# Sharing the PSUM bank evacuation between ScalarE and VectorE over the middle tiles, with the bias staging buffers moved

A Trainium2 kernel in raw Bass, reviewed for correctness before it was run.

## The reference

~~~python
import numpy as np
import jax
import jax.numpy as jnp
def _softmax(x, axis=-1):
    return jax.nn.softmax(x, axis=axis)
def _gelu(x):
    return jax.nn.gelu(x, approximate=True)
def _silu(x):
    return jax.nn.silu(x)
def _sigmoid(x):
    return jax.nn.sigmoid(x)
def _layernorm(x, axis=-1, eps=1e-05):
    m = jnp.mean(x, axis=axis, keepdims=True)
    v = jnp.var(x, axis=axis, keepdims=True)
    return (x - m) / jnp.sqrt(v + eps)
def _scatter_add(tgt, idx, src, axis=0):
    return tgt.at[idx].add(src)
def _segment_sum(src, seg, n):
    return jax.ops.segment_sum(src, seg, n)
kernel_name = 'mk_rec_standalone_d1_rec_r8_a6f00c'
def setup_inputs(seed: int=0):
    np.random.seed(seed)
    _w = jnp.asarray
    def _rec_inputs():
        import jax
        import jax.numpy as jnp
        _rk = jax.random.key(seed)
        r_sequence_ids = jax.random.randint(jax.random.fold_in(_rk, 1), (1024, 200), 35, 109962, jnp.int32)
        return r_sequence_ids
    r_sequence_ids = _rec_inputs()
    def _L0_rec_setup():
        import jax, jax.numpy as jnp
        import numpy as np
        N_ITEMS = 12500
        HIDDEN = 512
        BATCH = 64
        SEQ = 200
        key = jax.random.key(seed)
        k1, k2, k3 = jax.random.split(key, 3)
        sequence_ids = jax.random.randint(k1, (BATCH, SEQ), 0, 13750, dtype=jnp.int64 if jax.config.jax_enable_x64 else jnp.int32)
        emb_table = jax.random.normal(k2, (N_ITEMS, HIDDEN), dtype=jnp.float32) * 0.02
        proj_w = jax.random.normal(k3, (HIDDEN, N_ITEMS), dtype=jnp.float32) * 0.02
        proj_b = jnp.zeros((N_ITEMS,), dtype=jnp.float32)
        return {'sequence_ids': sequence_ids, 'emb_table': emb_table, 'proj_w': proj_w, 'proj_b': proj_b}
    _L0_rec_all = _L0_rec_setup()
    _L0_rec_in = {k: v for k, v in _L0_rec_all.items() if k in ('emb_table', 'proj_w', 'proj_b')}
    del _L0_rec_all
    return {'r_sequence_ids': r_sequence_ids, 'L0_rec_emb_table': _L0_rec_in['emb_table'], 'L0_rec_proj_w': _L0_rec_in['proj_w'], 'L0_rec_proj_b': _L0_rec_in['proj_b']}
def reference(r_sequence_ids, L0_rec_emb_table, L0_rec_proj_w, L0_rec_proj_b):
    import jax
    import jax.numpy as jnp
    def _L0_rec_ref(sequence_ids, emb_table, proj_w, proj_b):
        import jax, jax.numpy as jnp
        import numpy as np
        N_ITEMS = 12500
        HIDDEN = 512
        BATCH = 64
        SEQ = 200
        valid = sequence_ids < emb_table.shape[0]
        safe_ids = jnp.where(valid, sequence_ids, 0)
        seq_emb = emb_table[safe_ids]
        seq_emb = seq_emb * valid[..., None].astype(seq_emb.dtype)
        denom = jnp.maximum(valid.sum(axis=1, keepdims=True).astype(seq_emb.dtype), 1.0)
        user_repr = seq_emb.sum(axis=1) / denom
        logits = user_repr @ proj_w + proj_b
        return logits
    y = _L0_rec_ref(r_sequence_ids, L0_rec_emb_table, L0_rec_proj_w, L0_rec_proj_b)
    return y
_drawn_inputs = setup_inputs
def setup_inputs(seed=0):
    import zlib
    import numpy as np
    out = dict(_drawn_inputs(seed))
    spreads = {'L0_rec_proj_b': (0.0, 0.1)}
    factors = {'L0_rec_emb_table': 2.918, 'L0_rec_proj_w': 2.914}
    for name, (base, spread) in spreads.items():
        noise = np.random.default_rng([zlib.crc32(name.encode()), seed]).standard_normal(out[name].shape)
        drawn = base * np.exp(spread * noise) if base else spread * noise
        out[name] = jnp.asarray(drawn.astype(out[name].dtype))
    for name, factor in factors.items():
        out[name] = (out[name] * factor).astype(out[name].dtype)
    return out
~~~

## The kernel before

This version passed the check below.

~~~python
import concourse.bass as bass
from concourse import mybir
from contextlib import ExitStack
def mean_embedding_projection(nc, ids, table, proj, bias, out, FAST=26,
                              JOIN=(0, 10, 14, 17, 20, 22, 24, 26)):
    F32, F32R, BF16 = mybir.dt.float32, mybir.dt.float32r, mybir.dt.bfloat16
    I32, U32 = mybir.dt.int32, mybir.dt.uint32
    ALU, ACT, AX = mybir.AluOpType, mybir.ActivationFunctionType, mybir.AxisListType
    P = 128
    USERS, SEQ = ids.shape
    ITEMS, HID = table.shape
    TILES = USERS // P
    K = HID // P
    TOP = 8
    BW = 500
    NB = ITEMS // BW
    BACK = 1
    TURNS = TOP // BACK
    ROUNDS = 5
    SORTED = ROUNDS * TOP
    REST = SORTED - FAST
    REST_AT = 14
    LISTED = -(-FAST // TOP) * TOP
    RAW, SPLIT, BIAS, ROWS, PLACED, BANKS = 2, 5, 4, 12, 2, 6
    CH = 2
    ON_PE, DIAGS = ((0, FAST), (18, FAST), (24, FAST)), 4
    RAW_MORE, MORE_LOADS = 2, 16
    EARLY_TILES, EARLY_MORE = 5, 0
    PART_AT = (0, 32, 64)
    BIAS_ROWS = PART_AT[-1] + NB
    COLS = FAST * TILES
    GROUP, STAGE = 1, 12
    AGAIN = LISTED - FAST
    MORE = -(-(SEQ - FAST) // TOP)
    KEY_OPS = 4
    SORT_OPS = KEY_OPS + 2 * ROUNDS
    SORT_NEXT, SELECT_NEXT = (1, 5, 9, 13, 17), 19
    TURN_AHEAD, MEAN_AHEAD, REST_AHEAD, SUM_AHEAD = 1, 3, 3, 3
    RAW_AT, PARTS_AT = 2, 3
    VALUES, PLACE, TOTALS, BEFORE = P, P + REST, 2 * P, 2 * P + 2 * TILES
    assert NB * BW == ITEMS and FAST % CH == 0 and ROWS % CH == 0 and STAGE * GROUP * BW >= TILES * SEQ
    assert len(SORT_NEXT) == ROUNDS and PLACE < TOTALS
    assert NB <= PART_AT[1] and BIAS_ROWS <= P
    start = [max(0, q - (SPLIT - 1)) if t else 0 for t, q in enumerate(JOIN)]
    LOADS = start[-1] + NB
    steps = []
    for q in range(LOADS):
        for t in range(1, TILES):
            if JOIN[t] == q:
                steps += [(x, t, 1) for x in range(start[t], q)]
        here = [t for t in range(TILES) if JOIN[t] <= q < start[t] + NB]
        steps.append((q, here[0], len(here)))
    units = [(q, first + m) for q, first, n in steps for m in range(n)]
    UNITS = len(units)
    assert UNITS == TILES * NB
    first_unit = [min(r for r, (x, _) in enumerate(units) if x == q) for q in range(LOADS)]
    last_unit = [max(r for r, (x, _) in enumerate(units) if x == q) for q in range(LOADS)]
    joined = [min(r for r, (_, x) in enumerate(units) if x == t) for t in range(TILES)]
    stores, at = [], 0
    for q, first, n in steps:
        for m in range(0, n, GROUP):
            stores.append((at + m, q, first + m, min(GROUP, n - m)))
        at += n
    EARLY = joined[EARLY_TILES] + EARLY_MORE
    assert all(not r < EARLY < r + n for r, _, _, n in stores)
    late = sorted({q for q, _ in units[EARLY:]})
    late_first = [min(r for r, (x, _) in enumerate(units) if x == q and r >= EARLY) for q in late]
    late_last = [max(r for r, (x, _) in enumerate(units) if x == q) for q in late]
    pe_columns = [range(*ON_PE[t]) if t < len(ON_PE) else range(0) for t in range(TILES)]
    by_pe = [j in pe_columns[t] for t in range(TILES) for j in range(FAST)]
    nth = [sum(by_pe[x] == by_pe[c] for x in range(c)) for c in range(COLS)]
    dve_last = [max((c for c in range(FAST * t, FAST * (t + 1)) if not by_pe[c]), default=None) for t in range(TILES)]
    assert all(at % CH == 0 for pair in ON_PE for at in pair)
    def column_due(c):
        t, j = divmod(c, FAST)
        if by_pe[c]:
            return joined[t] - 2 - (FAST - 1 - j) // 3
        begin, end = joined[t - 1] - 2 if t > 1 else 0, joined[t] - SUM_AHEAD
        return begin + (end - begin) * j // (dve_last[t] - FAST * t)
    raw_slot = [q % (RAW + RAW_MORE) if q < MORE_LOADS else q % RAW for q in range(LOADS)]
    raw_turn = [sum(raw_slot[x] == raw_slot[q] for x in range(q + 1)) for q in range(LOADS)]
    raw_last = [max((x for x in range(q) if raw_slot[x] == raw_slot[q]), default=None) for q in range(LOADS)]
    assert MORE_LOADS < JOIN[TILES // 2]
    split_due = [None] * SPLIT + [min(last_unit[q - SPLIT] + 1, first_unit[q] - 1) for q in range(SPLIT, LOADS)]
    w_view = proj.rearrange("(k p) n -> p k n", p=P)
    out_view = out.rearrange("(m p) n -> p m n", p=P)
    ids_view = ids.rearrange("(m p) s -> p m s", p=P)
    bias_view = bias.rearrange("(b n) -> b n", n=BW)
    ctx = ExitStack()
    with ctx:
        def sb(name, shape, dt):
            return ctx.enter_context(nc.sbuf_tensor(name, shape, dt))
        def sem(name):
            return ctx.enter_context(nc.semaphore(name))
        ids_sb = sb("ids_sb", [P, TILES, SEQ], I32)
        shift = sb("shift", [P, SEQ], F32)
        key = sb("key", [P, SEQ], F32)
        top = sb("top", [P, TILES, SORTED], F32)
        index = sb("index", [P, TILES, SORTED], U32)
        count = sb("count", [P, TILES], F32)
        count1 = sb("count1", [P, TILES], F32)
        inv_count = sb("inv_count", [P, TILES], F32)
        limit = sb("limit", [P, MORE], I32)
        ones = sb("ones", [P, 1], F32)
        zero = sb("zero", [P, 1], F32)
        hit = sb("hit", [1, TILES, MORE], F32)
        rounds_f = sb("rounds_f", [1, 2 * TILES], F32)
        need = sb("need", [1, 2 * TILES], I32)
        many = sb("many", [P, 2 * TILES], BF16)
        fits = sb("fits", [P, TILES], F32)
        misses = sb("misses", [P, TILES], F32)
        rest = sb("rest", [P, TILES], BF16)
        before = sb("before", [P, TILES], F32)
        through = sb("through", [P, TILES], F32)
        ones_b = sb("ones_b", [P, P], BF16)
        earlier = sb("earlier", [P, P], BF16)
        slot_col = sb("slot_col", [P, 1], I32)
        slots = sb("slots", [P, P], F32)
        own_slot = sb("own_slot", [P, 1], F32)
        select = sb("select", [P, P], F32)
        mask = sb("mask", [P, TILES, FAST], F32)
        diag = sb("diag", [P, DIAGS, P], F32)
        pick = sb("pick", [BIAS_ROWS, NB], BF16)
        placed = sb("placed", [P, PLACED, P], F32)
        rank = sb("rank", [P, 1], F32)
        chosen = sb("chosen", [P, REST], F32)
        value = sb("value", [P, 1], F32)
        rest_index = sb("rest_index", [P, TILES], U32)
        rest_rows = sb("rest_rows", [P, HID], F32)
        rest_mean = sb("rest_mean", [P, HID], F32)
        rows = sb("rows", [P, ROWS, HID], F32)
        mean = sb("mean", [P, HID], F32)
        ident = sb("ident", [P, P], F32)
        with ExitStack() as over_means:
            raw_more = []
            for part in ("hi", "lo"):
                over_means.enter_context(nc.sbuf_tensor(f"before_raw_{part}", [P, TILES // 2, K * P], F32))
                raw_more.append(over_means.enter_context(nc.sbuf_tensor(f"raw_at_{part}", [P, K, BW], F32)))
                over_means.enter_context(nc.sbuf_tensor(f"behind_raw_{part}", [P, TILES // 2 * K * P - K * BW], F32))
        mean_hi = sb("mean_hi", [P, TILES, K * P], F32R)
        mean_lo = sb("mean_lo", [P, TILES, K * P], F32R)
        fb_key = sb("fb_key", [P, SEQ + AGAIN], F32)
        fb_top = sb("fb_top", [P, TOP], F32)
        fb_index = sb("fb_index", [P, TOP], U32)
        fb_rows = sb("fb_rows", [P, BACK, HID], F32)
        w_raw = sb("w_raw", [P, RAW, K, BW], F32)
        with ExitStack() as over_halves:
            last_halves = []
            for part in ("hi", "lo"):
                over_halves.enter_context(nc.sbuf_tensor(f"before_diags_{part}", [P, SPLIT - 1, K, BW], F32))
                last_halves.append(over_halves.enter_context(nc.sbuf_tensor(f"diags_at_{part}", [P, K * BW], F32)))
        w_hi = sb("w_hi", [P, SPLIT, K, BW], F32R)
        w_lo = sb("w_lo", [P, SPLIT, K, BW], F32R)
        bias_sb = sb("bias_sb", [P, BIAS, BW], F32)
        stage = sb("stage", [P, STAGE, GROUP, BW], F32)
        slot_row = diag[:, 0].bitcast(I32)
        first_diags = [half[:, P * i:P * (i + 1)] for half in last_halves for i in range(K * BW // P)]
        start_area = stage[:].rearrange("p g m n -> p (g m n)")
        valid = start_area[:, 0:TILES * SEQ].rearrange("p (t s) -> p t s", t=TILES)
        over = start_area[:, TILES * SEQ:TILES * (SEQ + MORE)].rearrange("p (t r) -> p t r", t=TILES)
        bias_raw = bias_sb[0:BIAS_ROWS, RAW_AT]
        bias_parts = bias_sb[0:BIAS_ROWS, PARTS_AT].bitcast(BF16)[:, 0:BW]
        acc = ctx.enter_context(nc.psum_tensor("acc", [P, BANKS, 512], F32))
        turned = ctx.enter_context(nc.psum_tensor("turned", [P, K * P], F32))
        sums = ctx.enter_context(nc.psum_tensor("sums", [P, HID], F32))
        overs = sums[0:1]
        first_list = acc[:, BANKS - 1]
        s_ids0 = sem("first_ids_loaded")
        s_ids = sem("ids_loaded")
        s_const = sem("constants_set")
        s_ident = sem("identity_built")
        s_sort = sem("sort_steps")
        s_index = sem("index_ready")
        s_totals = sem("totals_summed")
        s_before = sem("places_summed")
        s_select = sem("select_steps")
        s_listed = sem("rests_listed")
        s_placed = sem("places_ready")
        s_slot = sem("slot_steps")
        s_rest_index = sem("rest_index_ready")
        s_rest_zeroed = sem("rest_rows_zeroed")
        s_rest_rows = sem("rest_rows_gathered")
        s_rest = sem("rests_summed")
        s_rest_mean = sem("rest_means_ready")
        s_count = sem("count_steps")
        s_overs = sem("overs_summed")
        s_need = sem("needs_ready")
        s_zeroed = sem("rows_zeroed")
        s_rows = [sem(f"rows_gathered{i}") for i in range(ROWS)]
        s_added = sem("columns_added_by_tensor")
        s_summed = sem("columns_summed")
        s_cleared = sem("sums_cleared")
        s_mean = sem("means_ready")
        s_turned = sem("means_turned")
        s_mean_hi = sem("mean_hi_ready")
        s_mean_lo = sem("mean_lo_ready")
        s_fb = [sem(f"branch_steps{t}") for t in range(TILES)]
        s_fb_go = sem("branch_index_ready")
        s_fb_rows = sem("branch_rows_gathered")
        s_pool_passed = sem("pool_passed")
        s_dve_passed = sem("dve_passed")
        s_raw = [sem(f"w_loaded{i}") for i in range(RAW + RAW_MORE)]
        s_bias = [sem(f"bias_loaded{i}") for i in range(BIAS)]
        s_w_hi = sem("w_hi_ready")
        s_w_lo = sem("w_lo_ready")
        s_product = sem("products_done")
        s_moved_early = sem("banks_freed_early")
        s_moved = sem("banks_freed")
        s_masks = sem("masks_ready")
        s_diag = sem("diagonals_ready")
        s_bias_zero = sem("bias_rows_zeroed")
        s_bias_raw = sem("bias_rows_loaded")
        s_bias_hi = sem("bias_high_ready")
        s_bias_parts = sem("bias_split_steps")
        s_pick = sem("pick_steps")
        s_stored = [sem(f"stored{i}") for i in range(STAGE)]
        block = ctx.enter_context(nc.Block())
        def further(engine, t):
            return engine.value_load(need[0:1, t + TILES:t + TILES + 1], min_val=0, max_val=MORE)
        def further_before(engine, t):
            return engine.value_load(need[0:1, t:t + 1], min_val=0, max_val=MORE * TILES)
        def wait_moved(engine, n):
            if n <= EARLY:
                engine.wait_ge(s_moved_early, n)
            else:
                engine.wait_ge(s_moved, n - EARLY)
        def wait_used(engine, c):
            engine.wait_ge(s_added if by_pe[c] else s_summed, nth[c] + 1)
        def raw(q):
            return w_raw[:, raw_slot[q]] if raw_slot[q] < RAW else raw_more[raw_slot[q] - RAW][:]
        def diagonal_of(c):
            return first_diags[c] if c < FAST else diag[:, nth[c] % DIAGS]
        def list_of(t):
            return turned if t else first_list
        @block.sync
        def _(sp):
            def load_w(q):
                if raw_last[q] is not None:
                    sp.wait_ge(s_w_lo, raw_last[q] + 1)
                sp.dma_start(raw(q), w_view[:, :, bass.ts(q % NB, BW)]).then_inc(s_raw[raw_slot[q]], 16)
            def load_bias(i):
                if i == PARTS_AT:
                    sp.wait_ge(s_product, EARLY)
                elif i >= BIAS:
                    sp.wait_ge(s_moved, late_last[i - BIAS] + 1 - EARLY)
                sp.dma_start(bias_sb[:, i % BIAS], bias_view[late[i] % NB:late[i] % NB + 1].to_broadcast([P, BW])).then_inc(
                    s_bias[i % BIAS], 16)
            def store(g):
                r, q, first, n = stores[g]
                wait_moved(sp, r + n)
                sp.dma_start(out_view[:, first:first + n, bass.ts(q % NB, BW)],
                             stage[:, g % STAGE, 0:n]).then_inc(s_stored[g % STAGE], 16)
            sp.dma_start(ids_sb[:, 0], ids_view[:, 0]).then_inc(s_ids0, 16)
            sp.dma_start(ids_sb[:, 1:], ids_view[:, 1:]).then_inc(s_ids, 16)
            for q in range(RAW):
                load_w(q)
            sp.wait_ge(s_bias_zero, 1)
            for at in PART_AT:
                sp.dma_start(bias_raw[at:at + NB], bias_view).then_inc(s_bias_raw, 16)
            first_loads = [q for q in range(LOADS) if raw_last[q] is None or raw_last[q] < SPLIT]
            for q in first_loads[RAW:]:
                load_w(q)
            sp.wait_ge(s_bias_parts, 3)
            for r in range(UNITS):
                for g in range(len(stores)):
                    if stores[g][0] + stores[g][3] - 1 == r:
                        store(g)
                for q in range(len(first_loads), LOADS):
                    if split_due[raw_last[q]] == r:
                        load_w(q)
                for i in range(len(late)):
                    if r == (joined[EARLY_TILES - 1] if i < PARTS_AT else EARLY if i == PARTS_AT else late_last[i - BIAS]):
                        load_bias(i)
            for i in range(STAGE):
                sp.wait_ge(s_stored[i], 16 * len(range(i, len(stores), STAGE)))
        @block.gpsimd
        def _(pool):
            def alone():
                pool.sem_inc(s_pool_passed, 1)
            pool.memset(ident[:], 0.0).then_inc(s_ident, 1)
            pool.wait_ge(s_ident, 1)
            pool.affine_select(out=ident[:], in_=ident[:], compare_op=ALU.not_equal, fill=1.0, base=0,
                               pattern=[[-1, P]], channel_multiplier=1).then_inc(s_ident, 1)
            pool.iota(limit[:], pattern=[[TOP, MORE]], base=FAST, channel_multiplier=0).then_inc(s_ident, 1)
            pool.iota(slot_row, pattern=[[1, P]], base=0, channel_multiplier=0).then_inc(s_ident, 1)
            pool.iota(slot_col[:], pattern=[[1, 1]], base=0, channel_multiplier=1).then_inc(s_ident, 1)
            pool.memset(ones_b[:], 1.0).then_inc(s_ident, 1)
            pool.wait_ge(s_ident, 6)
            pool.affine_select(out=earlier[:], in_=ones_b[:], compare_op=ALU.is_ge, fill=0.0, base=-1,
                               pattern=[[1, P]], channel_multiplier=-1).then_inc(s_ident, 1)
            def gather(dst, column):
                return pool.indirect_dma_start(
                    out=dst, out_offset=None, in_=table,
                    in_offset=bass.IndirectOffsetOnAxis(ap=column, axis=0),
                    bounds_check=ITEMS - 1, oob_is_err=False)
            for t in range(TILES):
                for j in range(FAST):
                    c = FAST * t + j
                    if j == REST_AT:
                        pool.wait_ge(s_rest_index, t + 1)
                        if t:
                            pool.wait_ge(s_rest, t)
                        else:
                            pool.wait_ge(s_rest_zeroed, 1)
                        alone()
                        gather(rest_rows[:], rest_index[:, t:t + 1]).then_inc(s_rest_rows, 16)
                    if j % TOP == 0:
                        pool.wait_ge(s_index, ROUNDS * t + j // TOP + 1)
                    if c % CH == 0:
                        if c < ROWS:
                            pool.wait_ge(s_zeroed, c // CH + 1)
                        else:
                            wait_used(pool, c - ROWS + CH - 1)
                        alone()
                    elif j % TOP == 0:
                        alone()
                    gather(rows[:, c % ROWS], index[:, t, j:j + 1]).then_inc(s_rows[c % ROWS], 16)
                pool.wait_ge(s_need, 1)
                rounds = further(pool, t)
                with pool.If(rounds > 0):
                    rounds_before = further_before(pool, t)
                    with pool.Fori(0, rounds) as r:
                        for turn in range(TURNS):
                            pool.wait_ge(s_fb_go, TURNS * (rounds_before + r) + (turn + 1))
                            alone()
                            for c in range(BACK):
                                gather(fb_rows[:, c], fb_index[:, BACK * turn + c:BACK * turn + c + 1]).then_inc(
                                    s_fb_rows, 16)
        @block.scalar
        def _(act):
            def clear(g):
                nc.scalar.activation(rows[:, CH * g:CH * (g + 1)].rearrange("p c d -> p (c d)"),
                                     zero[:, 0:1].to_broadcast([P, CH * HID]), ACT.Copy).then_inc(s_zeroed, 1)
            def diagonal(c):
                if nth[c] >= len(pe_columns[0]) + DIAGS:
                    act.wait_ge(s_added, nth[c] - DIAGS + 1)
                t, j = divmod(c, FAST)
                nc.scalar.activation(diagonal_of(c), ident[:], ACT.Copy, scale=mask[:, t, j:j + 1]).then_inc(s_diag, 1)
            def move_out(r):
                g = max(x for x in range(len(stores)) if stores[x][0] <= r)
                if r == stores[g][0] and g >= STAGE:
                    act.wait_ge(s_stored[g % STAGE], 16 * (g // STAGE))
                act.wait_ge(s_product, r + 1)
                nc.scalar.activation(stage[:, g % STAGE, r - stores[g][0]], acc[:, r % BANKS, 0:BW],
                                     ACT.Copy).then_inc(s_moved_early, 1)
            def w_high(q):
                if q >= SPLIT:
                    act.wait_ge(s_product, last_unit[q - SPLIT] + 1)
                if q == SPLIT - 1:
                    act.wait_ge(s_added, len(pe_columns[0]))
                act.wait_ge(s_raw[raw_slot[q]], 16 * raw_turn[q])
                nc.scalar.activation(w_hi[:, q % SPLIT], raw(q), ACT.Copy).then_inc(s_w_hi, 1)
            def mean_high(t):
                act.wait_ge(s_turned, t + 1)
                if t == TILES // 2:
                    act.wait_ge(s_w_lo, MORE_LOADS)
                nc.scalar.activation(mean_hi[:, t], turned[:], ACT.Copy).then_inc(s_mean_hi, 1)
            def place(t):
                act.wait_ge(s_rest_index, t + 1)
                nc.scalar.activation(placed[:, t % PLACED], list_of(t)[:, 0:P], ACT.Copy).then_inc(s_placed, 1)
            def rest_share(t):
                if t < len(ON_PE):
                    act.wait_ge(s_added, sum(len(x) for x in pe_columns[0:t + 1]))
                act.wait_ge(s_rest, t + 1)
                nc.scalar.activation(rest_mean[:], turned[:], ACT.Copy,
                                     scale=inv_count[:, t:t + 1]).then_inc(s_rest_mean, 1)
            act.wait_ge(s_const, 1)
            for g in range(ROWS // CH):
                clear(g)
            nc.scalar.activation(rest_rows[:], zero[:, 0:1].to_broadcast([P, HID]), ACT.Copy).then_inc(s_rest_zeroed, 1)
            w_high(0)
            act.wait_ge(s_masks, 2)
            for c in pe_columns[0][0:8]:
                diagonal(c)
            act.wait_ge(s_bias_raw, 16 * len(PART_AT))
            nc.scalar.activation(bias_parts, bias_raw, ACT.Copy).then_inc(s_bias_hi, 1)
            for c in pe_columns[0][8:]:
                diagonal(c)
            place(0)
            w_high(1)
            w_high(2)
            w_high(3)
            rest_share(0)
            mean_high(0)
            w_high(4)
            for r in range(UNITS):
                if r in joined[:-1]:
                    place(joined.index(r) + 1)
                if r + TURN_AHEAD in joined[1:]:
                    mean_high(joined.index(r + TURN_AHEAD))
                for t in range(1, TILES):
                    if r + (2 if t < len(ON_PE) else REST_AHEAD) == joined[t]:
                        rest_share(t)
                for c in range(FAST, COLS):
                    if by_pe[c] and column_due(c) == r + 1:
                        diagonal(c)
                for q in range(SPLIT, LOADS):
                    if split_due[q] == r:
                        w_high(q)
                if r < EARLY:
                    move_out(r)
        @block.vector
        def _(dve):
            def alone():
                dve.sem_inc(s_dve_passed, 1)
            def keys(dst, t, step, at):
                dve.tensor_scalar(shift[:], ids_sb[:, t], 0.0, float(ITEMS), ALU.is_lt, ALU.mult).then_inc(step, 1)
                dve.wait_ge(step, at + 1)
                dve.tensor_tensor(dst, shift[:], ids_sb[:, t], ALU.add).then_inc(step, 1)
                dve.wait_ge(step, at + 2)
                dve.tensor_scalar(dst, dst, 0.0, -1.0, ALU.max, ALU.mult).then_inc(step, 1)
                dve.wait_ge(step, at + 3)
                dve.tensor_scalar(dst, dst, float(ITEMS), 0.0, ALU.add, ALU.max).then_inc(step, 1)
                dve.wait_ge(step, at + 4)
            def sort(t, r):
                at = SORT_OPS * t
                if r == 0:
                    keys(key[:], t, s_sort, at)
                eight = top[:, t, TOP * r:TOP * (r + 1)]
                dve.max(eight, key[:]).then_inc(s_sort, 1)
                dve.wait_ge(s_sort, at + KEY_OPS + 2 * r + 1)
                dve.tensor_scalar(index[:, t, TOP * r:TOP * (r + 1)], eight, -1.0, float(ITEMS),
                                  ALU.mult, ALU.add).then_inc(s_index, 1)
                dve.match_replace(key[:], eight, key[:], -1.0).then_inc(s_sort, 1)
                dve.wait_ge(s_sort, at + KEY_OPS + 2 * r + 2)
            def add_further(t):
                rounds = further(dve, t)
                with dve.If(rounds > 0):
                    rounds_before = further_before(dve, t)
                    keys(fb_key[:, 0:SEQ], t, s_fb[t], 0)
                    at = KEY_OPS
                    for r in range(LISTED // TOP):
                        dve.max(fb_top[:], fb_key[:, 0:SEQ]).then_inc(s_fb[t], 1)
                        dve.wait_ge(s_fb[t], at + 2 * r + 1)
                        dve.match_replace(fb_key[:, 0:SEQ], fb_top[:], fb_key[:, 0:SEQ], -1.0).then_inc(s_fb[t], 1)
                        dve.wait_ge(s_fb[t], at + 2 * r + 2)
                    at += 2 * (LISTED // TOP) + 1
                    dve.tensor_copy(fb_key[:, SEQ:], fb_top[:, TOP - AGAIN:]).then_inc(s_fb[t], 1)
                    dve.wait_ge(s_fb[t], at)
                    per_round = TOP + 2
                    with dve.Fori(0, rounds) as r:
                        step = per_round * r + at
                        dve.max(fb_top[:], fb_key[:]).then_inc(s_fb[t], 1)
                        dve.wait_ge(s_fb[t], step + 1)
                        alone()
                        dve.match_replace(fb_key[:], fb_top[:], fb_key[:], -1.0).then_inc(s_fb[t], 1)
                        dve.tensor_scalar(fb_index[:], fb_top[:], -1.0, float(ITEMS), ALU.mult, ALU.add)
                        for turn in range(TURNS):
                            dve.memset(fb_rows[:], 0.0).then_inc(s_fb_go, 1)
                            done = TURNS * (rounds_before + r) + (turn + 1)
                            dve.wait_ge(s_fb_rows, 16 * BACK * done)
                            for c in range(BACK):
                                dve.tensor_tensor(sums[:], sums[:], fb_rows[:, c], ALU.add).then_inc(s_fb[t], 1)
                                dve.wait_ge(s_fb[t], step + (2 + BACK * turn + c + 1))
                            alone()
            def add_column(c):
                t, j = divmod(c, FAST)
                dve.wait_ge(s_rows[c % ROWS], 16 * (c // ROWS + 1))
                if j == 0:
                    dve.wait_ge(s_mean, t)
                    dve.tensor_scalar(sums[:], rows[:, c % ROWS], mask[:, t, j:j + 1], None, ALU.mult).then_inc(s_summed, 1)
                else:
                    dve.wait_ge(s_summed, nth[c])
                    dve.scalar_tensor_tensor(sums[:], rows[:, c % ROWS], mask[:, t, j:j + 1], sums[:], ALU.mult,
                                             ALU.add).then_inc(s_summed, 1)
            def choose(t):
                if t:
                    dve.wait_ge(s_listed, t)
                dve.tensor_scalar(select[:], slots[:], through[:, t:t + 1], None, ALU.is_lt).then_inc(s_select, 1)
                dve.wait_ge(s_select, 2 * t + 1)
                dve.scalar_tensor_tensor(select[:], slots[:], before[:, t:t + 1], select[:], ALU.is_ge,
                                         ALU.mult).then_inc(s_select, 1)
            def fill_slots(t):
                dve.wait_ge(s_listed, t + 1)
                dve.tensor_scalar(rank[:], list_of(t)[:, PLACE:PLACE + 1], -1.0, own_slot[:], ALU.mult, ALU.add).then_inc(s_slot, 1)
                dve.wait_ge(s_slot, 3 * t + 1)
                dve.scalar_tensor_tensor(chosen[:], slots[:, 0:REST], rank[:], list_of(t)[:, VALUES:VALUES + REST],
                                         ALU.is_equal, ALU.mult).then_inc(s_slot, 1)
                dve.wait_ge(s_slot, 3 * t + 2)
                dve.tensor_reduce(value[:], chosen[:], AX.X, ALU.add).then_inc(s_slot, 1)
                dve.wait_ge(s_slot, 3 * t + 3)
                dve.tensor_scalar(rest_index[:, t:t + 1], value[:], -1.0, float(ITEMS),
                                  ALU.mult, ALU.add).then_inc(s_rest_index, 1)
            def sum_further(t):
                if t:
                    dve.wait_ge(s_summed, nth[dve_last[t]] + 1)
                else:
                    dve.memset(sums[:], 0.0).then_inc(s_cleared, 1)
                    dve.wait_ge(s_cleared, 1)
                add_further(t)
            def mean_of(t):
                if t:
                    dve.wait_ge(s_turned, t)
                dve.wait_ge(s_rest_mean, t + 1)
                dve.scalar_tensor_tensor(mean[:], sums[:], inv_count[:, t:t + 1], rest_mean[:], ALU.mult,
                                         ALU.add).then_inc(s_mean, 1)
            def mean_low(t):
                dve.wait_ge(s_mean_hi, t + 1)
                dve.tensor_tensor(mean_lo[:, t], turned[:], mean_hi[:, t].bitcast(F32), ALU.subtract).then_inc(
                    s_mean_lo, 1)
            def w_low(q):
                dve.wait_ge(s_w_hi, q + 1)
                half = K // 2
                dve.tensor_tensor(w_lo[:, q % SPLIT, 0:half], raw(q)[:, 0:half],
                                  w_hi[:, q % SPLIT, 0:half].bitcast(F32), ALU.subtract)
                dve.tensor_tensor(w_lo[:, q % SPLIT, half:], raw(q)[:, half:],
                                  w_hi[:, q % SPLIT, half:].bitcast(F32), ALU.subtract).then_inc(s_w_lo, 1)
            def move_out(r):
                q, _ = units[r]
                g = max(x for x in range(len(stores)) if stores[x][0] <= r)
                i = late.index(q)
                if r == late_first[i]:
                    dve.wait_ge(s_bias[i % BIAS], 16 * (i // BIAS + 1))
                if r == stores[g][0] and g >= STAGE:
                    dve.wait_ge(s_stored[g % STAGE], 16 * (g // STAGE))
                dve.wait_ge(s_product, r + 1)
                dve.tensor_tensor(stage[:, g % STAGE, r - stores[g][0]], acc[:, r % BANKS, 0:BW],
                                  bias_sb[:, i % BIAS], ALU.add).then_inc(s_moved, 1)
            dve.memset(zero[:], 0.0).then_inc(s_const, 1)
            dve.memset(ones[:], 1.0).then_inc(s_const, 1)
            dve.memset(bias_raw, 0.0).then_inc(s_bias_zero, 1)
            dve.wait_ge(s_ids0, 16)
            for r in range(ROUNDS):
                sort(0, r)
            dve.wait_ge(s_ids, 16)
            dve.tensor_scalar(valid, ids_sb[:], float(ITEMS), None, ALU.is_lt).then_inc(s_count, 1)
            dve.wait_ge(s_count, 1)
            dve.tensor_reduce(count[:], valid, AX.X, ALU.add).then_inc(s_count, 1)
            dve.wait_ge(s_count, 2)
            dve.tensor_scalar(many[:, 0:TILES], count[:], -float(FAST), 0.0, ALU.add, ALU.max).then_inc(s_count, 1)
            dve.tensor_scalar(many[:, TILES:], count[:], float(SORTED), None, ALU.is_gt).then_inc(s_count, 1)
            dve.tensor_scalar(count1[:], count[:], 1.0, None, ALU.max).then_inc(s_count, 1)
            dve.wait_ge(s_ident, 7)
            dve.tensor_tensor(over, count[:].rearrange("p (t o) -> p t o", o=1).to_broadcast([P, TILES, MORE]),
                              limit[:].rearrange("p (o r) -> p o r", o=1).to_broadcast([P, TILES, MORE]),
                              ALU.is_gt).then_inc(s_count, 1)
            dve.tensor_copy(slots[:], slot_row).then_inc(s_masks, 1)
            dve.wait_ge(s_masks, 1)
            dve.tensor_tensor(mask[:], count[:].rearrange("p (t o) -> p t o", o=1).to_broadcast([P, TILES, FAST]),
                              slots[:, 0:FAST].rearrange("p (o j) -> p o j", o=1).to_broadcast([P, TILES, FAST]),
                              ALU.is_gt).then_inc(s_masks, 1)
            dve.tensor_copy(own_slot[:], slot_col[:])
            dve.wait_ge(s_count, 5)
            dve.reciprocal(inv_count[:], count1[:]).then_inc(s_count, 1)
            dve.wait_ge(s_totals, 1)
            dve.tensor_scalar(misses[:], first_list[:, TOTALS + TILES:TOTALS + 2 * TILES], 0.5, None, ALU.is_lt).then_inc(s_count, 1)
            dve.wait_ge(s_count, 8)
            dve.scalar_tensor_tensor(fits[:], first_list[:, TOTALS:TOTALS + TILES], P + 0.5, misses[:], ALU.is_lt,
                                     ALU.mult).then_inc(s_count, 1)
            dve.wait_ge(s_count, 9)
            dve.tensor_tensor(rest[:], many[:, 0:TILES], fits[:], ALU.mult).then_inc(s_count, 1)
            dve.tensor_scalar(misses[:], fits[:], -1.0, 1.0, ALU.mult, ALU.add).then_inc(s_count, 1)
            dve.wait_ge(s_overs, 1)
            dve.tensor_scalar(hit[:].rearrange("o t r -> o (t r)"), overs[0:1, 0:TILES * MORE], 1.0, None,
                              ALU.min).then_inc(s_count, 1)
            dve.wait_ge(s_before, 1)
            dve.tensor_copy(before[:], first_list[:, BEFORE:BEFORE + TILES]).then_inc(s_count, 1)
            dve.wait_ge(s_count, 13)
            dve.tensor_tensor(through[:], before[:], rest[:], ALU.add).then_inc(s_count, 1)
            dve.wait_ge(s_count, 14)
            choose(0)
            dve.tensor_tensor(hit[:], hit[:], misses[0:1].rearrange("o (t r) -> o t r", r=1).to_broadcast([1, TILES, MORE]),
                              ALU.mult).then_inc(s_count, 1)
            fill_slots(0)
            low, lowest = (slice(at, at + NB) for at in PART_AT[1:])
            dve.tensor_tensor(pick[:], ident[0:BIAS_ROWS, 0:NB], ident[0:BIAS_ROWS, low], ALU.add).then_inc(s_pick, 1)
            dve.wait_ge(s_pick, 1)
            dve.tensor_tensor(pick[:], pick[:], ident[0:BIAS_ROWS, lowest], ALU.add).then_inc(s_pick, 1)
            dve.wait_ge(s_count, 15)
            dve.memset(rounds_f[:, 0:1], 0.0)
            for t in range(1, TILES):
                dve.tensor_reduce(rounds_f[:, t:t + 1], hit[:, 0:t].rearrange("o t r -> o (t r)"), AX.X, ALU.add)
            dve.tensor_reduce(rounds_f[:, TILES:], hit[:], AX.X, ALU.add).then_inc(s_count, 1)
            dve.wait_ge(s_count, 16)
            dve.tensor_copy(need[:], rounds_f[:]).then_inc(s_need, 1)
            dve.wait_ge(s_need, 1)
            for r in range(ROUNDS):
                sort(1, r)
            dve.wait_ge(s_bias_hi, 1)
            dve.tensor_tensor(bias_parts[low], bias_raw[low], bias_parts[low], ALU.subtract)
            dve.tensor_tensor(bias_raw[lowest], bias_raw[lowest], bias_parts[lowest], ALU.subtract).then_inc(s_bias_parts, 1)
            dve.wait_ge(s_bias_parts, 1)
            dve.tensor_copy(bias_parts[lowest], bias_raw[lowest]).then_inc(s_bias_parts, 1)
            dve.wait_ge(s_bias_parts, 2)
            dve.tensor_tensor(bias_parts[lowest], bias_raw[lowest], bias_parts[lowest], ALU.subtract).then_inc(
                s_bias_parts, 1)
            w_low(0)
            choose(1)
            w_low(1)
            sum_further(0)
            w_low(2)
            for r in range(ROUNDS):
                sort(2, r)
            mean_of(0)
            w_low(3)
            mean_low(0)
            for c in range(FAST, FAST + 4):
                add_column(c)
            fill_slots(1)
            w_low(4)
            for r in range(UNITS):
                if r >= EARLY:
                    move_out(r)
                if r and r in joined[:-1]:
                    fill_slots(joined.index(r) + 1)
                for q in range(SPLIT, LOADS):
                    if split_due[q] == r:
                        w_low(q)
                for t in range(1, len(ON_PE)):
                    if r + 2 == joined[t]:
                        mean_of(t)
                for c in range(FAST, COLS):
                    if not by_pe[c] and column_due(c) == r and c >= FAST + 4:
                        add_column(c)
                        t, j = divmod(c, FAST)
                        if 1 < t and t + 1 < TILES and j in SORT_NEXT:
                            sort(t + 1, SORT_NEXT.index(j))
                        if t + 1 < TILES and j == (SELECT_NEXT if t > 1 else 15):
                            choose(t + 1)
                for t in range(1, TILES):
                    if r + MEAN_AHEAD == joined[t]:
                        sum_further(t)
                        if t >= len(ON_PE):
                            mean_of(t)
                if r + TURN_AHEAD + 1 in joined[1:]:
                    mean_low(joined.index(r + TURN_AHEAD + 1))
        @block.tensor
        def _(pe):
            def turn(t):
                pe.wait_ge(s_mean, t + 1)
                if t:
                    pe.wait_ge(s_mean_lo, t)
                for k in range(K):
                    last = nc.tensor.transpose(turned[:, k * P:(k + 1) * P], mean[:, k * P:(k + 1) * P], ident[:])
                last.then_inc(s_turned, 1)
            def list_rest(t):
                pe.wait_ge(s_select, 2 * t + 2)
                if t:
                    pe.wait_ge(s_mean_lo, t)
                place_in = list_of(t)
                nc.tensor.transpose(place_in[:, 0:P], select[:], ident[:])
                nc.tensor.matmul(place_in[:, VALUES:VALUES + REST], select[:], top[:, t, FAST:SORTED], start=True, stop=True)
                nc.tensor.matmul(place_in[:, PLACE:PLACE + 1], select[:], before[:, t:t + 1],
                                 start=True, stop=True).then_inc(s_listed, 1)
            def sum_rest(t):
                pe.wait_ge(s_placed, t + 1)
                pe.wait_ge(s_rest_rows, 16 * (t + 1))
                nc.tensor.matmul(turned[:], placed[:, t % PLACED], rest_rows[:], start=t > 0,
                                 stop=t >= len(ON_PE)).then_inc(s_rest, 1)
            def sum_column(c):
                t, j = divmod(c, FAST)
                pe.wait_ge(s_rows[c % ROWS], 16 * (c // ROWS + 1))
                pe.wait_ge(s_diag, nth[c] + 1)
                nc.tensor.matmul(turned[:], diagonal_of(c), rows[:, c % ROWS], start=j == 0,
                                 stop=j == FAST - 1).then_inc(s_added, 1)
            pe.wait_ge(s_count, 6)
            pe.wait_ge(s_const, 2)
            pe.wait_ge(s_ident, 7)
            nc.tensor.matmul(first_list[:, TOTALS:TOTALS + 2 * TILES], ones_b[:], many[:], start=True, stop=True).then_inc(s_totals, 1)
            nc.tensor.matmul(overs[0:1, 0:TILES * MORE], ones[:], start_area[:, TILES * SEQ:TILES * (SEQ + MORE)],
                             start=True, stop=True).then_inc(s_overs, 1)
            pe.wait_ge(s_count, 10)
            nc.tensor.matmul(first_list[:, BEFORE:BEFORE + TILES], earlier[:], rest[:], start=True, stop=True).then_inc(s_before, 1)
            pe.wait_ge(s_count, 14)
            list_rest(0)
            for c in pe_columns[0]:
                if c == FAST - CH:
                    sum_rest(0)
                sum_column(c)
            turn(0)
            pe.wait_ge(s_bias_parts, 3)
            pe.wait_ge(s_pick, 2)
            for r in range(UNITS):
                for t in range(1, TILES):
                    if r == (column_due(FAST * t + ON_PE[t][0]) if t < len(ON_PE) else joined[t] - REST_AHEAD):
                        sum_rest(t)
                for c in range(FAST, COLS):
                    if by_pe[c] and column_due(c) == r:
                        sum_column(c)
                if r + TURN_AHEAD in joined[1:]:
                    turn(joined.index(r + TURN_AHEAD))
                q, t = units[r]
                if r == first_unit[q]:
                    pe.wait_ge(s_w_lo, q + 1)
                if r >= BANKS:
                    wait_moved(pe, r - BANKS + 1)
                bank = acc[:, r % BANKS, 0:BW]
                if r == joined[t]:
                    pe.wait_ge(s_mean_hi, t + 1)
                for part in range(3):
                    if r == joined[t] and part == 2:
                        pe.wait_ge(s_mean_lo, t + 1)
                    for k in range(K):
                        hi, lo = (x[:, t, k * P:(k + 1) * P] for x in (mean_hi, mean_lo))
                        high, low = (x[:, q % SPLIT, k] for x in (w_hi, w_lo))
                        first, second = ((hi, high), (hi, low), (lo, high))[part]
                        last = nc.tensor.matmul(bank, first, second, start=part + k == 0,
                                                stop=part == 2 and k == K - 1 and r >= EARLY)
                if r in joined[:-1]:
                    list_rest(t + 1)
                if r < EARLY:
                    last = nc.tensor.matmul(bank, pick[:, q % NB:q % NB + 1].to_broadcast([BIAS_ROWS, P]), bias_parts,
                                            start=False, stop=True)
                last.then_inc(s_product, 1)
_INS = ["r_sequence_ids", "L0_rec_emb_table", "L0_rec_proj_w", "L0_rec_proj_b"]
def kernel(**inputs):
    import numpy as _np
    import concourse.bacc as _bacc
    from concourse import mybir as _mybir
    from concourse.bass_utils import run_bass_kernel_spmd as _run
    nc = _bacc.Bacc("TRN2", target_bir_lowering=False, num_devices=1)
    arrays, args = {}, []
    for name in _INS:
        a = _np.ascontiguousarray(inputs[name])
        arrays[f"in_{name}_dram"] = a
        args.append(nc.dram_tensor(f"in_{name}_dram", a.shape, _mybir.dt.from_np(a.dtype), kind="ExternalInput").ap())
    shape = (arrays["in_r_sequence_ids_dram"].shape[0], arrays["in_L0_rec_proj_w_dram"].shape[1])
    args.append(nc.dram_tensor("out_0_dram", shape, _mybir.dt.float32, kind="ExternalOutput").ap())
    mean_embedding_projection(nc, *args)
    r = _run(nc, [arrays], core_ids=[0])
    return r.results[0]["out_0_dram"]
~~~

## The change

The change removes the single point where moving finished banks out passes from ScalarE to VectorE. ScalarE takes every unit before the fourth tile joins, the two engines alternate until the sixth tile joins, and VectorE takes the rest. A per-unit table `by_act` and a rank `nth_moved` replace the single `EARLY` threshold, so every consumer waits on the semaphore of the engine that moved that unit. The split bias rows get a tensor of their own, the raw bias rows move into the start area of `stage`, and `stage` shrinks to 11 slots to pay for it.

~~~diff
--- before.py
+++ after.py
@@ -24,20 +24,20 @@
     RAW, SPLIT, BIAS, ROWS, PLACED, BANKS = 2, 5, 4, 12, 2, 6
     CH = 2
     ON_PE, DIAGS = ((0, FAST), (18, FAST), (24, FAST)), 4
     RAW_MORE, MORE_LOADS = 2, 16
-    EARLY_TILES, EARLY_MORE = 5, 0
+    ACT_TILES, BOTH_TILES = 3, 5
     PART_AT = (0, 32, 64)
     BIAS_ROWS = PART_AT[-1] + NB
     COLS = FAST * TILES
-    GROUP, STAGE = 1, 12
+    GROUP, STAGE = 1, 11
     AGAIN = LISTED - FAST
     MORE = -(-(SEQ - FAST) // TOP)
     KEY_OPS = 4
     SORT_OPS = KEY_OPS + 2 * ROUNDS
     SORT_NEXT, SELECT_NEXT = (1, 5, 9, 13, 17), 19
     TURN_AHEAD, MEAN_AHEAD, REST_AHEAD, SUM_AHEAD = 1, 3, 3, 3
-    RAW_AT, PARTS_AT = 2, 3
+    RAW_AT = TILES * (SEQ + -(-(SEQ - FAST) // TOP))
     VALUES, PLACE, TOTALS, BEFORE = P, P + REST, 2 * P, 2 * P + 2 * TILES
     assert NB * BW == ITEMS and FAST % CH == 0 and ROWS % CH == 0 and STAGE * GROUP * BW >= TILES * SEQ
     assert len(SORT_NEXT) == ROUNDS and PLACE < TOTALS
     assert NB <= PART_AT[1] and BIAS_ROWS <= P
@@ -60,13 +60,13 @@
     for q, first, n in steps:
         for m in range(0, n, GROUP):
             stores.append((at + m, q, first + m, min(GROUP, n - m)))
         at += n
-    EARLY = joined[EARLY_TILES] + EARLY_MORE
-    assert all(not r < EARLY < r + n for r, _, _, n in stores)
-    late = sorted({q for q, _ in units[EARLY:]})
-    late_first = [min(r for r, (x, _) in enumerate(units) if x == q and r >= EARLY) for q in late]
-    late_last = [max(r for r, (x, _) in enumerate(units) if x == q) for q in late]
+    by_act = [r < joined[ACT_TILES] or r < joined[BOTH_TILES] and r % 2 == 0 for r in range(UNITS)]
+    nth_moved = [sum(by_act[x] == by_act[r] for x in range(r)) for r in range(UNITS)]
+    late = sorted({units[r][0] for r in range(UNITS) if not by_act[r]})
+    late_first = [min(r for r, (x, _) in enumerate(units) if x == q and not by_act[r]) for q in late]
+    late_last = [max(r for r, (x, _) in enumerate(units) if x == q and not by_act[r]) for q in late]
     pe_columns = [range(*ON_PE[t]) if t < len(ON_PE) else range(0) for t in range(TILES)]
     by_pe = [j in pe_columns[t] for t in range(TILES) for j in range(FAST)]
     nth = [sum(by_pe[x] == by_pe[c] for x in range(c)) for c in range(COLS)]
     dve_last = [max((c for c in range(FAST * t, FAST * (t + 1)) if not by_pe[c]), default=None) for t in range(TILES)]
@@ -119,8 +119,9 @@
         own_slot = sb("own_slot", [P, 1], F32)
         select = sb("select", [P, P], F32)
         mask = sb("mask", [P, TILES, FAST], F32)
         diag = sb("diag", [P, DIAGS, P], F32)
+        bias_parts = sb("bias_parts", [BIAS_ROWS, BW], BF16)
         pick = sb("pick", [BIAS_ROWS, NB], BF16)
         placed = sb("placed", [P, PLACED, P], F32)
         rank = sb("rank", [P, 1], F32)
         chosen = sb("chosen", [P, REST], F32)
@@ -157,10 +158,9 @@
         first_diags = [half[:, P * i:P * (i + 1)] for half in last_halves for i in range(K * BW // P)]
         start_area = stage[:].rearrange("p g m n -> p (g m n)")
         valid = start_area[:, 0:TILES * SEQ].rearrange("p (t s) -> p t s", t=TILES)
         over = start_area[:, TILES * SEQ:TILES * (SEQ + MORE)].rearrange("p (t r) -> p t r", t=TILES)
-        bias_raw = bias_sb[0:BIAS_ROWS, RAW_AT]
-        bias_parts = bias_sb[0:BIAS_ROWS, PARTS_AT].bitcast(BF16)[:, 0:BW]
+        bias_raw = start_area[0:BIAS_ROWS, RAW_AT:RAW_AT + BW]
         acc = ctx.enter_context(nc.psum_tensor("acc", [P, BANKS, 512], F32))
         turned = ctx.enter_context(nc.psum_tensor("turned", [P, K * P], F32))
         sums = ctx.enter_context(nc.psum_tensor("sums", [P, HID], F32))
         overs = sums[0:1]
@@ -203,10 +203,10 @@
         s_bias = [sem(f"bias_loaded{i}") for i in range(BIAS)]
         s_w_hi = sem("w_hi_ready")
         s_w_lo = sem("w_lo_ready")
         s_product = sem("products_done")
-        s_moved_early = sem("banks_freed_early")
-        s_moved = sem("banks_freed")
+        s_moved_by_act = sem("banks_freed_by_act")
+        s_moved_by_dve = sem("banks_freed_by_dve")
         s_masks = sem("masks_ready")
         s_diag = sem("diagonals_ready")
         s_bias_zero = sem("bias_rows_zeroed")
         s_bias_raw = sem("bias_rows_loaded")
@@ -218,13 +218,10 @@
         def further(engine, t):
             return engine.value_load(need[0:1, t + TILES:t + TILES + 1], min_val=0, max_val=MORE)
         def further_before(engine, t):
             return engine.value_load(need[0:1, t:t + 1], min_val=0, max_val=MORE * TILES)
-        def wait_moved(engine, n):
-            if n <= EARLY:
-                engine.wait_ge(s_moved_early, n)
-            else:
-                engine.wait_ge(s_moved, n - EARLY)
+        def wait_moved(engine, r):
+            engine.wait_ge(s_moved_by_act if by_act[r] else s_moved_by_dve, nth_moved[r] + 1)
         def wait_used(engine, c):
             engine.wait_ge(s_added if by_pe[c] else s_summed, nth[c] + 1)
         def raw(q):
             return w_raw[:, raw_slot[q]] if raw_slot[q] < RAW else raw_more[raw_slot[q] - RAW][:]
@@ -238,17 +235,15 @@
                 if raw_last[q] is not None:
                     sp.wait_ge(s_w_lo, raw_last[q] + 1)
                 sp.dma_start(raw(q), w_view[:, :, bass.ts(q % NB, BW)]).then_inc(s_raw[raw_slot[q]], 16)
             def load_bias(i):
-                if i == PARTS_AT:
-                    sp.wait_ge(s_product, EARLY)
-                elif i >= BIAS:
-                    sp.wait_ge(s_moved, late_last[i - BIAS] + 1 - EARLY)
+                if i >= BIAS:
+                    wait_moved(sp, late_last[i - BIAS])
                 sp.dma_start(bias_sb[:, i % BIAS], bias_view[late[i] % NB:late[i] % NB + 1].to_broadcast([P, BW])).then_inc(
                     s_bias[i % BIAS], 16)
             def store(g):
                 r, q, first, n = stores[g]
-                wait_moved(sp, r + n)
+                wait_moved(sp, r + n - 1)
                 sp.dma_start(out_view[:, first:first + n, bass.ts(q % NB, BW)],
                              stage[:, g % STAGE, 0:n]).then_inc(s_stored[g % STAGE], 16)
             sp.dma_start(ids_sb[:, 0], ids_view[:, 0]).then_inc(s_ids0, 16)
             sp.dma_start(ids_sb[:, 1:], ids_view[:, 1:]).then_inc(s_ids, 16)
@@ -268,9 +263,9 @@
                 for q in range(len(first_loads), LOADS):
                     if split_due[raw_last[q]] == r:
                         load_w(q)
                 for i in range(len(late)):
-                    if r == (joined[EARLY_TILES - 1] if i < PARTS_AT else EARLY if i == PARTS_AT else late_last[i - BIAS]):
+                    if r == (joined[ACT_TILES - 1] if i < BIAS else late_last[i - BIAS]):
                         load_bias(i)
             for i in range(STAGE):
                 sp.wait_ge(s_stored[i], 16 * len(range(i, len(stores), STAGE)))
         @block.gpsimd
@@ -341,9 +336,9 @@
                 if r == stores[g][0] and g >= STAGE:
                     act.wait_ge(s_stored[g % STAGE], 16 * (g // STAGE))
                 act.wait_ge(s_product, r + 1)
                 nc.scalar.activation(stage[:, g % STAGE, r - stores[g][0]], acc[:, r % BANKS, 0:BW],
-                                     ACT.Copy).then_inc(s_moved_early, 1)
+                                     ACT.Copy).then_inc(s_moved_by_act, 1)
             def w_high(q):
                 if q >= SPLIT:
                     act.wait_ge(s_product, last_unit[q - SPLIT] + 1)
                 if q == SPLIT - 1:
@@ -372,9 +367,9 @@
             act.wait_ge(s_masks, 2)
             for c in pe_columns[0][0:8]:
                 diagonal(c)
             act.wait_ge(s_bias_raw, 16 * len(PART_AT))
-            nc.scalar.activation(bias_parts, bias_raw, ACT.Copy).then_inc(s_bias_hi, 1)
+            nc.scalar.activation(bias_parts[:], bias_raw, ACT.Copy).then_inc(s_bias_hi, 1)
             for c in pe_columns[0][8:]:
                 diagonal(c)
             place(0)
             w_high(1)
@@ -396,9 +391,9 @@
                         diagonal(c)
                 for q in range(SPLIT, LOADS):
                     if split_due[q] == r:
                         w_high(q)
-                if r < EARLY:
+                if by_act[r]:
                     move_out(r)
         @block.vector
         def _(dve):
             def alone():
@@ -514,9 +509,9 @@
                 if r == stores[g][0] and g >= STAGE:
                     dve.wait_ge(s_stored[g % STAGE], 16 * (g // STAGE))
                 dve.wait_ge(s_product, r + 1)
                 dve.tensor_tensor(stage[:, g % STAGE, r - stores[g][0]], acc[:, r % BANKS, 0:BW],
-                                  bias_sb[:, i % BIAS], ALU.add).then_inc(s_moved, 1)
+                                  bias_sb[:, i % BIAS], ALU.add).then_inc(s_moved_by_dve, 1)
             dve.memset(zero[:], 0.0).then_inc(s_const, 1)
             dve.memset(ones[:], 1.0).then_inc(s_const, 1)
             dve.memset(bias_raw, 0.0).then_inc(s_bias_zero, 1)
             dve.wait_ge(s_ids0, 16)
@@ -598,9 +593,9 @@
                 add_column(c)
             fill_slots(1)
             w_low(4)
             for r in range(UNITS):
-                if r >= EARLY:
+                if not by_act[r]:
                     move_out(r)
                 if r and r in joined[:-1]:
                     fill_slots(joined.index(r) + 1)
                 for q in range(SPLIT, LOADS):
@@ -682,9 +677,9 @@
                 q, t = units[r]
                 if r == first_unit[q]:
                     pe.wait_ge(s_w_lo, q + 1)
                 if r >= BANKS:
-                    wait_moved(pe, r - BANKS + 1)
+                    wait_moved(pe, r - BANKS)
                 bank = acc[:, r % BANKS, 0:BW]
                 if r == joined[t]:
                     pe.wait_ge(s_mean_hi, t + 1)
                 for part in range(3):
@@ -694,13 +689,13 @@
                         hi, lo = (x[:, t, k * P:(k + 1) * P] for x in (mean_hi, mean_lo))
                         high, low = (x[:, q % SPLIT, k] for x in (w_hi, w_lo))
                         first, second = ((hi, high), (hi, low), (lo, high))[part]
                         last = nc.tensor.matmul(bank, first, second, start=part + k == 0,
-                                                stop=part == 2 and k == K - 1 and r >= EARLY)
+                                                stop=part == 2 and k == K - 1 and not by_act[r])
                 if r in joined[:-1]:
                     list_rest(t + 1)
-                if r < EARLY:
-                    last = nc.tensor.matmul(bank, pick[:, q % NB:q % NB + 1].to_broadcast([BIAS_ROWS, P]), bias_parts,
+                if by_act[r]:
+                    last = nc.tensor.matmul(bank, pick[:, q % NB:q % NB + 1].to_broadcast([BIAS_ROWS, P]), bias_parts[:],
                                             start=False, stop=True)
                 last.then_inc(s_product, 1)
 _INS = ["r_sequence_ids", "L0_rec_emb_table", "L0_rec_proj_w", "L0_rec_proj_b"]
 def kernel(**inputs):
~~~

## The check

The check is the build for the chip, then a run in the instruction-level simulator with its race detector on. The run must end, and the outputs must be finite and agree with the reference within bounds. The ways it can end:

A. it passes
B. a data race: two accesses to the same memory (SBUF, PSUM or DRAM) that nothing orders, a PSUM bank conflict among them
C. a semaphore race: a wait that different increments can meet, or an increment or clear that is not ordered with a wait and can change what the wait sees
D. deadlock or hang: instructions wait on each other for ever, whether the build finds the cycle, the simulator stops, or the run times out
E. NaN or inf turns up in an output or on the way
F. wrong values: finite, but they differ from the reference by more than the check allows
G. a read of memory that was never written or still holds another tile's data, or an access out of bounds
H. the build refuses the kernel: no space, an operand or instruction that the hardware rules do not allow, or a check of the builder such as low-precision accumulation
I. the chip stops the program with an error

## The review, before the run

**Numbers.** TILES=8, NB=25, 200 units, and `joined` = 0, 10, 22, 35, 51, 65, 81, 98. ScalarE moves r<35 and even r in 36..64. VectorE moves odd r in 35..63 and all r≥65.

**Bias slots (least trusted place).**
- `late` is now 13, 15, 16, 17, 18, …, 46; load 14 is absent because its only unit past 34 is r=36, on ScalarE. Rotation is by index in `late` over four slots, while use is out of order (q=17 at r=39, q=16 at r=51).
- Slot 0: q=13 is read at 35, then q=18 at 43..65, q=22 at 69..98, q=26 from 102.
- Slot 1: q=15 at 37, q=19 at 47..66, q=23 at 75..99.
- Slot 2: q=16 at 51, q=20 at 55..81, q=24 at 85..100.
- Slot 3: q=17 at 39..41, q=21 at 61..82, q=25 at 92..101.
- Every successor's first read follows its predecessor's last. The reload waits with `wait_moved(sp, late_last[i - BIAS])`, and VectorE waits at `late_first` for `16 * (i // BIAS + 1)`. SP issues index 7 before 6, but each slot has its own semaphore, so counts stay exact.

**PSUM banks.** Unit r uses bank r%6, and PE waits `wait_moved(pe, r - BANKS)`, the previous user of that bank. `nth_moved[r] + 1` counts only the same engine's moves, and each semaphore is raised by one engine in order. ScalarE and VectorE read different units, and a bank gets its next unit only after that wait. The rule in the Trainium skill's "PSUM — Partial Sum Buffer" against two engines in one bank and quadrant therefore holds.

**Stage.** Slot r%11 is rewritten after `s_stored[g % STAGE]` reaches `16 * (g // STAGE)`. For g=36 that is 48, from stores 3, 14 and 25. The store itself waited for its mover, so a slot passing from ScalarE to VectorE is ordered through SP.

**Raw bias in the start area.** `RAW_AT` is 8·222=1776, so `bias_raw` covers columns 1776..2275, past `valid` (0..1599) and `over` (1600..1775), within 5500. It lies in stage slots 3 and 4. Its last reader raises `s_bias_parts` to 3. PE waits for that before unit 0, and `move_out(3)` waits on `s_product`, so the overwrite is ordered. All 89 rows are zeroed before the three DMAs (`s_bias_zero`). `bias_parts` is now separate, so dropping the wait on `s_product, EARLY` is sound.

**Deadlock.** VectorE now blocks on `s_product` at odd r from 35, before the rest of its iteration. No PE unit r needs VectorE work emitted at iteration r or later:
- `w_low(18)`..`w_low(22)` come at 36, 37, 38, 52, 53; PE first needs them at 43, 47, 55, 60, 69.
- For t=4, `mean_of` is at the end of 48 and `mean_low` at the end of 49. `turn(4)` is in PE iteration 50, and unit 51 needs the results. For t=5 these are 62, 63, 64 and 65.
- At r=35, `move_out(35)` precedes `fill_slots(4)`. The product increment is on the last projection matmul, before `list_rest(4)`, and `choose(4)` ran at 29. ScalarE's `place(4)` waits for `fill_slots(4)`, and unit 35 needs bank move 29 and its tile's means, which come from earlier iterations. r=51 has the same shape.
- SP's `load_w(20)` at r=36 needs `w_low(18)` from VectorE iteration 36, and `w_high(20)` uses it at 38. There is no cycle.

**Accumulation flags.** For ScalarE units the bias matmul closes the group with `stop=True`; for VectorE units the last projection matmul does, by `not by_act[r]`. Each unit gets its bias exactly once.

**Build.** No use of `EARLY`, `PARTS_AT` or the old semaphores remains. SBUF falls by 2000 bytes per partition for `stage` and rises by about 1000 for `bias_parts`. The overlays of raw weights on the means, and of diagonals on the halves, keep their sizes. Operand dtypes and partition starts (0, 32, 64) are unchanged.

**Numerics.** Moving units from the split-bias matmul to an fp32 VectorE add does not reduce precision.

Chances: A 91%, B 3%, C 1%, D 2%, E 0.5%, F 1%, G 0.5%, H 1%, I 0%.

Forecast: A.

## The result

The version passed the check. It also gave the right result on a Trainium2 chip.

## Why

The result rests on one passed check and one correct chip run. The orderings below are read from the code. The altered versions named here were not run.

**Two engines now free banks.** With `joined` = 0, 10, 22, 35, 51, 65, 81, 98, ScalarE moves every unit below 35 and the even units 36 to 64. VectorE moves the odd units 35 to 63 and everything from 65. A wait on one semaphore therefore does not by itself cover the other engine's units.

The code copes because each waiter names a unit: `wait_moved(pe, r - BANKS)` picks that unit's mover and waits for `nth_moved[r] + 1`. For unit 41 PE waits for unit 35, VectorE's first, so value 1 on `s_moved_by_dve`. For unit 42 it waits for unit 36, so value 36 on `s_moved_by_act`. Each semaphore has one incrementing engine working in order.

Had the old argument `r - BANKS + 1` stayed, unit 41 would have waited for ScalarE's unit 36, which is not the previous user of bank 5. Unit 35 would still have been covered, because PE would already have waited for it at unit 40; the cost would have been one bank of run-ahead.

**Stage slots change hands.** With 11 slots, an odd number, units 36 and 47 share slot 3 but have different movers. Unit 47's mover waits for `16 * (g // STAGE)` = 64 on that slot's semaphore, that is, for stores 3, 14, 25 and 36. Store 36 was issued only after SP waited for its mover. So the order runs from ScalarE through SP and the DMA to VectorE, and needs no single engine's program order to join the two moves.

**Bias slots.** `late` is now 13, 15, 16, 17, 18 and on. The filter `not by_act[r]` in `late_first` is essential. Load 16 has units 32, 33, 34, 38 and 51, and only 51 is VectorE's. Unfiltered, its first unit would be 32, which VectorE never moves, so the wait at `r == late_first[i]` would be skipped.

With the filter, load 16 is read at 51. Load 20 refills the slot after `wait_moved(sp, late_last[i - BIAS])` and is first read at 55. Only VectorE reads these slots, so a wait on its count alone is enough.

**Bias parts.** PE reads `bias_parts` for ScalarE's units up to 64, while the first bias loads now start at SP's trip 22. In the old place, a slot of `bias_sb`, the load would have overwritten it. The separate tensor makes removing `sp.wait_ge(s_product, EARLY)` sound.

The raw rows sit in columns 1776 to 2275 of the start area, behind `over`, which ends at 1775. Their last reader completes `s_bias_parts` at 3. PE waits for that before its unit loop, and ScalarE's `move_out(3)` and `move_out(4)` follow the products.

**Progress.** In VectorE's loop `move_out(35)` stands before `fill_slots(4)`. In PE's trip 35 the last projection matmul, which carries the product increment because unit 35 is not `by_act`, stands before `list_rest(4)`. VectorE waits for that matmul, which needs unit 29's bank and operands prepared earlier.

Later, `mean_low(4)` at the end of VectorE's trip 49 waits for ScalarE's `mean_high(4)`, which stands in ScalarE's trip 50 before that trip's move. That in turn waits for `turn(4)`, at the head of PE's trip 50. The turn needs `mean_of(4)`, which VectorE issued in trip 48, so the chain leads back to finished work.

**Values.** Each unit gets its bias once: by the extra matmul under `if by_act[r]:`, or by VectorE's add. The `stop` flags follow the same table.

**Not settled.** No timing is shown, so whether the split helps is open. Nor is it shown whether the `add_further` branch took any rounds on these inputs.

## On a chip

The check's race detector counts PSUM bank conflicts, but a simulator pass does not show real timing. Two engines in one PSUM bank and quadrant at once are, by the Trainium skill's "PSUM — Partial Sum Buffer", reported by the hardware as an error instead of arbitrated. Here the semaphores in the code keep ScalarE, VectorE and PE apart per bank, and the chip run gave the right result. That is one correct run, and it says nothing about speed.

## The review in hindsight

The forecast was right. The deciding step was computing `joined` and then the owner of each unit, which turned every wait into a checkable number. The bias part is the strongest: it worked out that "load 14 is absent because its only unit past 34 is r=36, on ScalarE", and checked each slot's reader ranges although use is out of order. The remark that the product increment at unit 35 sits on the projection matmul before `list_rest(4)` closed the likeliest cycle.

One real gap is in the progress argument. It states "No PE unit r needs VectorE work emitted at iteration r or later", but does not follow the path through the Pool queue. `sum_rest(4)` in PE's trip 48 waits for a gather that needs `s_rest_index` from `fill_slots(4)` and free row slots. The statement holds: `fill_slots(4)` is in VectorE's trip 35, and the freed columns are due by then.

The stage example of unit 36 shows only ScalarE after ScalarE. Unit 47 after 36 would have shown an actual change of hands, although the sentence after it covers that case.

## What to carry to other kernels

When one in-order producer is split into two, a count no longer means that everything before it is done. List every waiter and check that it names the unit it needs, the engine that handles it and its rank on that engine. Recompute the first and last user of each rotating buffer over the units that really use it, because a wait that an engine issues only in its own branch for a unit is never issued if that unit is handled elsewhere. If a buffer is moved out of a shared area, check that every dropped wait protected only the old sharing and that the new area is free for the data's whole life.
